# A change to a kernel

A Trainium2 kernel in Tile. Each change is traced through the code before it is run; then its result is given, and at the end why.

## The reference

~~~python
import numpy as np
import jax
import jax.numpy as jnp
def _softmax(x, axis=-1):
    return jax.nn.softmax(x, axis=axis)
def _gelu(x):
    return jax.nn.gelu(x, approximate=True)
def _silu(x):
    return jax.nn.silu(x)
def _sigmoid(x):
    return jax.nn.sigmoid(x)
def _layernorm(x, axis=-1, eps=1e-05):
    m = jnp.mean(x, axis=axis, keepdims=True)
    v = jnp.var(x, axis=axis, keepdims=True)
    return (x - m) / jnp.sqrt(v + eps)
def _scatter_add(tgt, idx, src, axis=0):
    return tgt.at[idx].add(src)
def _segment_sum(src, seg, n):
    return jax.ops.segment_sum(src, seg, n)
kernel_name = 'mk_flamingo_gated_d1_seqx_r2_88a314'
def setup_inputs(seed: int=0):
    np.random.seed(seed)
    _w = jnp.asarray
    def _rec_inputs():
        import jax
        import jax.numpy as jnp
        _rk = jax.random.key(seed)
        x = 7.22e-05 + 1 * jax.random.normal(jax.random.fold_in(_rk, 1), (4, 2048, 512), jnp.float32)
        _lenS = 2048 - jax.random.randint(jax.random.fold_in(_rk, 7), (4,), 0, max(1, 2048 // 4) + 1, jnp.int32)
        _lenS2 = 128 - jax.random.randint(jax.random.fold_in(_rk, 8), (4,), 0, max(1, 128 // 4) + 1, jnp.int32)
        _ctx_1024P = jax.random.normal(jax.random.fold_in(_rk, 11), (4, 16, 512), jnp.float32)
        _ctx_1024c = jax.random.dirichlet(jax.random.fold_in(_rk, 511), 0.3 * jnp.ones((16,), jnp.float32), (4, 128))
        _ctx_1024t = jnp.einsum('bsk,bkd->bsd', _ctx_1024c, _ctx_1024P)
        _ctx_1024t = _ctx_1024t * jax.lax.rsqrt(jnp.mean(jnp.square(_ctx_1024t)) + 1e-12) * 0.953939
        ctx_1024 = -1.52775e-05 + 0.999936 * (_ctx_1024t + 0.3 * jax.random.normal(jax.random.fold_in(_rk, 611), (4, 128, 512), jnp.float32))
        _g = jax.random.normal(jax.random.fold_in(_rk, 9001), (2, 1), jnp.float32)
        _g = jnp.sign(_g) * jnp.maximum(jnp.abs(_g), 1.0) + (_g == 0) * 1.0
        g_xattn = _g[0]
        g_ffn = _g[1]
        return (x, ctx_1024, g_xattn, g_ffn)
    x, ctx_1024, g_xattn, g_ffn = _rec_inputs()
    def _L0_xattn_setup():
        import jax, jax.numpy as jnp
        import numpy as np
        HIDDEN = 512
        key = jax.random.key(seed)
        ks = jax.random.split(key, 8)
        s = 1.0 / np.sqrt(HIDDEN)
        return {'query': jax.random.normal(ks[0], (8, 512, HIDDEN), dtype=jnp.float32), 'ref': jax.random.normal(ks[1], (8, 2048, HIDDEN), dtype=jnp.float32), 'Wq': jax.random.normal(ks[2], (HIDDEN, HIDDEN), dtype=jnp.float32) * s, 'bq': jax.random.normal(ks[3], (HIDDEN,), dtype=jnp.float32) * s, 'Wk': jax.random.normal(ks[4], (HIDDEN, HIDDEN), dtype=jnp.float32) * s, 'bk': jax.random.normal(ks[5], (HIDDEN,), dtype=jnp.float32) * s, 'Wv': jax.random.normal(ks[6], (HIDDEN, HIDDEN), dtype=jnp.float32) * s, 'bv': jax.random.normal(ks[7], (HIDDEN,), dtype=jnp.float32) * s}
    _L0_xattn_all = _L0_xattn_setup()
    _L0_xattn_in = {k: v for k, v in _L0_xattn_all.items() if k in ('Wq', 'bq', 'Wk', 'bk', 'Wv', 'bv')}
    del _L0_xattn_all
    def _L0_ffn_setup():
        import jax, jax.numpy as jnp
        import numpy as np
        D_MODEL = 512
        D_FF = 2048
        NUM_EXPERTS = 8
        B, N = (16, 512)
        key = jax.random.key(seed)
        ks = jax.random.split(key, 7)
        s_in = 1.0 / np.sqrt(D_MODEL)
        s_ff = 1.0 / np.sqrt(D_FF)
        return {'x': jax.random.normal(ks[0], (B, N, D_MODEL), dtype=jnp.float32), 'Wr': jax.random.uniform(ks[1], (D_MODEL, NUM_EXPERTS), jnp.float32, -s_in, s_in), 'br': jax.random.uniform(ks[2], (NUM_EXPERTS,), jnp.float32, -s_in, s_in), 'W1': jax.random.uniform(ks[3], (NUM_EXPERTS, D_MODEL, D_FF), jnp.float32, -s_in, s_in), 'b1': jax.random.uniform(ks[4], (NUM_EXPERTS, D_FF), jnp.float32, -s_in, s_in), 'W2': jax.random.uniform(ks[5], (NUM_EXPERTS, D_FF, D_MODEL), jnp.float32, -s_ff, s_ff), 'b2': jax.random.uniform(ks[6], (NUM_EXPERTS, D_MODEL), jnp.float32, -s_ff, s_ff)}
    _L0_ffn_all = _L0_ffn_setup()
    _L0_ffn_in = {k: v for k, v in _L0_ffn_all.items() if k in ('Wr', 'br', 'W1', 'b1', 'W2', 'b2')}
    del _L0_ffn_all
    return {'x': x, 'ctx_1024': ctx_1024, 'g_xattn': g_xattn, 'g_ffn': g_ffn, 'L0_xattn_Wq': _L0_xattn_in['Wq'], 'L0_xattn_bq': _L0_xattn_in['bq'], 'L0_xattn_Wk': _L0_xattn_in['Wk'], 'L0_xattn_bk': _L0_xattn_in['bk'], 'L0_xattn_Wv': _L0_xattn_in['Wv'], 'L0_xattn_bv': _L0_xattn_in['bv'], 'L0_ffn_Wr': _L0_ffn_in['Wr'], 'L0_ffn_br': _L0_ffn_in['br'], 'L0_ffn_W1': _L0_ffn_in['W1'], 'L0_ffn_b1': _L0_ffn_in['b1'], 'L0_ffn_W2': _L0_ffn_in['W2'], 'L0_ffn_b2': _L0_ffn_in['b2']}
def reference(x, ctx_1024, g_xattn, g_ffn, L0_xattn_Wq, L0_xattn_bq, L0_xattn_Wk, L0_xattn_bk, L0_xattn_Wv, L0_xattn_bv, L0_ffn_Wr, L0_ffn_br, L0_ffn_W1, L0_ffn_b1, L0_ffn_W2, L0_ffn_b2):
    import jax
    import jax.numpy as jnp
    def _L0_xattn_ref(query, ref, Wq, bq, Wk, bk, Wv, bv):
        import jax, jax.numpy as jnp
        import numpy as np
        HIDDEN = 512
        norm_fact = 1.0 / np.sqrt(HIDDEN).astype(np.float32)
        Q = query @ Wq + bq
        K = ref @ Wk + bk
        V = ref @ Wv + bv
        scores = jnp.einsum('bqh,bkh->bqk', Q, K)
        attn = jax.nn.softmax(scores, axis=-1) * norm_fact
        return jnp.einsum('bqk,bkh->bqh', attn, V)
    def _L0_ffn_ref(x, Wr, br, W1, b1, W2, b2):
        import jax, jax.numpy as jnp
        import numpy as np
        D_MODEL = 512
        D_FF = 2048
        NUM_EXPERTS = 8
        B, N = (16, 512)
        scores = jnp.einsum('bh,he->be', x.mean(axis=1), Wr) + br
        top1 = jnp.argmax(scores, axis=-1)
        w1 = W1[top1]
        c1 = b1[top1]
        w2 = W2[top1]
        c2 = b2[top1]
        h = jax.nn.relu(jnp.einsum('bnh,bhf->bnf', x, w1) + c1[:, None, :])
        out = jnp.einsum('bnf,bfh->bnh', h, w2) + c2[:, None, :]
        return out
    x = x + jnp.tanh(g_xattn[0]) * _L0_xattn_ref(_layernorm(x, axis=-1), ctx_1024, L0_xattn_Wq, L0_xattn_bq, L0_xattn_Wk, L0_xattn_bk, L0_xattn_Wv, L0_xattn_bv)
    x = x + jnp.tanh(g_ffn[0]) * _L0_ffn_ref(_layernorm(x, axis=-1), L0_ffn_Wr, L0_ffn_br, L0_ffn_W1, L0_ffn_b1, L0_ffn_W2, L0_ffn_b2)
    return x
_drawn_inputs = setup_inputs
def setup_inputs(seed=0):
    import zlib
    import numpy as np
    out = dict(_drawn_inputs(seed))
    spreads = {}
    factors = {'L0_xattn_bq': 22.725,
     'L0_xattn_bk': 64.0,
     'L0_xattn_bv': 38.444,
     'L0_ffn_b1': 5.918,
     'L0_ffn_b2': 4.733}
    for name, (base, spread) in spreads.items():
        noise = np.random.default_rng([zlib.crc32(name.encode()), seed]).standard_normal(out[name].shape)
        drawn = base * np.exp(spread * noise) if base else spread * noise
        out[name] = jnp.asarray(drawn.astype(out[name].dtype))
    for name, factor in factors.items():
        out[name] = (out[name] * factor).astype(out[name].dtype)
    return out
~~~

## The kernel

This version passes the check below. Parts that the changes do not touch are left out, as marked.

~~~python
from contextlib import ExitStack
import numpy as np
import concourse.bacc as bacc
import concourse.bass as bass
import concourse.tile as tile
from concourse import mybir
from concourse.bass_utils import run_bass_kernel_spmd
from concourse.masks import make_identity
F32 = mybir.dt.float32
I32 = mybir.dt.int32
AF = mybir.ActivationFunctionType
ALU = mybir.AluOpType
AX = mybir.AxisListType
PSUM = bass.MemoryType.PSUM
# ... lines 15 to 26 stand in the diff
        return v.reshape(-1, P).T
    return {
        "x": x,
        "xT": x.reshape(B, NB, P, 4, KC, P).transpose(0, 1, 5, 4, 3, 2),
        "cxT": cx.reshape(B, -1, KC, P).transpose(3, 0, 2, 1),
        "g_x": i["g_xattn"],
        "g_f": i["g_ffn"],
        "WqT": inner(i["L0_xattn_Wq"].T),
        "Wk": inner(i["L0_xattn_Wk"]),
        "Wv": inner(i["L0_xattn_Wv"]),
        "bqk": np.concatenate([columns(i["L0_xattn_bq"]), columns(i["L0_xattn_bk"])], 1),
# ... lines 38 to 46 stand in the diff
    nc = tc.nc
    B, N, H = x.shape
    S = cxT.shape[3]
    E, FF = W1.shape[0], b1.shape[2] * P
# ... lines 51 to 58 stand in the diff
    const = pool("const", 1)
    small = pool("small", 2)
    dram = pool("dram", 1, space=DRAM)
    def rows(t, b, blk):
        return t[b, blk * TB : (blk + 1) * TB, :].rearrange("(p s) h -> p s h", s=4)
    ident = const.tile([P, P], F32, name="ident")
    make_identity(nc, ident)
# ... lines 66 to 68 left out
    gf = const.tile([P, 1], F32, name="gf")
    wr = const.tile([P, KC, E], F32, name="wr")
    brb = const.tile([P, E], F32, name="brb")
    cq = const.tile([P, B * S], F32, name="cq")
    bqk_t = const.tile([P, 2 * KC], F32, name="bqk_t")
    with nc.allow_non_contiguous_dma(reason="small constants"):
        nc.scalar.dma_start(gx, g_x.partition_broadcast(P))
        nc.scalar.dma_start(gf, g_f.partition_broadcast(P))
        nc.scalar.dma_start(bqk_t, bqk)
        nc.scalar.dma_start(brb, br.partition_broadcast(P))
        nc.scalar.dma_start(wr, Wr)
    nc.scalar.activation(gx, gx, AF.Tanh)
    nc.scalar.activation(gf, gf, AF.Tanh)
    nc.vector.tensor_scalar(gx, gx, float(1.0 / np.sqrt(H).astype(np.float32)), None, ALU.mult)
    iota_e = const.tile([P, E], F32, name="iota_e")
# ... lines 84 to 100 stand in the diff
        xt = xp.tile([P, 4, H], F32, tag="x", name=f"x_{b}_{blk}")
        nc.sync.dma_start(xt, rows(x, b, blk))
        yield
        def statistics():
            mv = small.tile([P, 4, 2], F32, tag="mv", name="mv", bufs=4)
            for t in range(4):
                st = small.tile([P, 6], F32, tag="st", name="st", bufs=4)
                nc.vector.bn_stats(st, xt[:, t, :])
                nc.vector.bn_aggr(mv[:, t, :], st)
                if t % 2:
                    yield
            rstd = small.tile([P, 4], F32, tag="rstd", name="rstd", bufs=4)
            ve = small.tile([P, 4], F32, tag="ve", name="ve", bufs=4)
            nc.vector.tensor_scalar(ve, mv[:, :, 1], EPS, None, ALU.add)
            nc.gpsimd.tensor_tensor(rstd, ve, mhalf, ALU.pow)
            return mv, rstd
        _, rstd = yield from statistics()
        psc = ps_a.tile([P, 4, S], F32, tag="pa", name="psc")
        sc = wk.tile([P, 4, S], F32, tag="wk", name="sc")
        for t in range(4):
# ... lines 121 to 129 left out
            if t % 2:
                yield
        nmax = small.tile([P, 4], F32, tag="nmax", name="nmax", bufs=4)
        ssum = small.tile([P, 4], F32, tag="ssum", name="ssum", bufs=4)
        nc.vector.tensor_reduce(nmax, sc, AX.X, ALU.max, negate=True)
        for t in range(4):
            nc.scalar.activation(
                sc[:, t, :], sc[:, t, :], AF.Exp,
                bias=nmax[:, t : t + 1], accum_out=ssum[:, t : t + 1],
            )
        coef = small.tile([P, 4], F32, tag="coef", name="coef", bufs=4)
        nc.vector.reciprocal(coef, ssum)
        nc.vector.tensor_scalar(coef, coef, gx, None, ALU.mult)
        yield
        pp = ps_t.tile([P, TB], F32, tag="pt", name="pp")
        for t in range(4):
            nc.tensor.transpose(pp[:, t * P : (t + 1) * P], sc[:, t, :], ident)
        pT = wk.tile([P, TB], F32, tag="wk", name="pT")
        nc.scalar.copy(pT, pp)
        yield
        for t in range(4):
            pav = ps_a.tile([P, H], F32, tag="pa", name="pav")
            nc.tensor.matmul(pav, lhsT=pT[:, t * P : (t + 1) * P], rhs=Vb, start=True, stop=True)
# ... lines 153 to 164 stand in the diff
                bias=shift[:, t : t + 1], scale=rstd[:, t : t + 1],
            )
            if t % 2:
# ... lines 168 to 174 stand in the diff
                nc.tensor.transpose(
                    pt[:, t * P : (t + 1) * P], z[:, t, kc * P : (kc + 1) * P], ident
                )
            nc.scalar.activation(
                zT[:, kc, :], pt, AF.Copy, accum_out=zsum[b][:, kc, blk : blk + 1]
            )
            if kc % 2:
                yield
        nc.sync.dma_start(z2d[b, blk], zT)
        yield
# ... lines 185 to 192 stand in the diff
        M0 = sp.tile([P, KC, S], F32, name="M0")
        V0 = sp.tile([P, H], F32, name="V0")
        MV[0] = (M0, V0)
        ctxT0 = sp.tile([P, 1, KC, S], F32, name="ctxT0")
        ctxTr = sp.tile([P, B - 1, KC, S], F32, name="ctxTr")
        w = {name: sp.tile([P, KC, H], F32, name=f"w{name}") for name in ("k", "q", "v")}
        nc.sync.dma_start(ctxT0, cxT[:, 0:1])
        nc.sync.dma_start(w["k"], Wk)
        nc.sync.dma_start(w["q"], WqT)
        bvb = sp.tile([P, H], F32, name="bvb")
        with nc.allow_non_contiguous_dma(reason="bias"):
            nc.scalar.dma_start(bvb, bv.partition_broadcast(P))
        bqb = sp.tile([P, KC, P], F32, name="bqb")
        nc.vector.tensor_copy(bqb, bqk_t[:, 0:KC].unsqueeze(2).to_broadcast([P, KC, P]))
        streams = [attention(0, blk, pools) for blk in range(NBLK)]
        next(streams[0])
        nc.sync.dma_start(w["v"], Wv)
        nc.sync.dma_start(ctxTr, cxT[:, 1:B])
        for m in range(KC):
            st = small.tile([P, 6], F32, tag="st", name="st", bufs=4)
            mq = small.tile([P, 2], F32, tag="mq", name="mq", bufs=2)
# ... lines 214 to 218 left out
        def keys(cT, n, KT, M, pc_out):
# ... lines 220 to 238 left out
            pc = ps_k.tile([P, n * S], F32, tag="pk", name="pc")
            for m in range(KC):
                nc.tensor.matmul(
                    pc, lhsT=bqb[:, m, :], rhs=KT[:, m, :], start=m == 0, stop=m == KC - 1
                )
            nc.scalar.copy(pc_out, pc)
        def values(cT, V):
            pv = ps_k.tile([P, H], F32, tag="pk", name="pv")
# ... lines 247 to 250 left out
            nc.vector.tensor_tensor(V, pv, bvb, ALU.add)
        KT0 = sp.tile([P, KC, S], F32, name="KT0")
        keys(ctxT0, 1, KT0, lambda kc: M0[:, kc : kc + 1, :], cq[:, 0:S])
        values(ctxT0[:, 0], V0)
        live = list(streams)
        skew = 4
        step = 0
        while any(live):
            for i, g in enumerate(live):
                if g is not None and step >= skew * i and next(g, StopIteration) is StopIteration:
                    live[i] = None
            step += 1
        KTr = sp.tile([P, KC, (B - 1) * S], F32, name="KTr")
        Ms = sp.tile([P, B - 1, KC, S], F32, name="Ms")
        keys(ctxTr, B - 1, KTr, lambda kc: Ms[:, :, kc, :], cq[:, S : B * S])
        Vs = sp.tile([P, B - 1, H], F32, name="Vs")
        for b in range(1, B):
            values(ctxTr[:, b - 1], Vs[:, b - 1, :])
            nc.scalar.dma_start(Md[b], Ms[:, b - 1, :, :])
# ... lines 270 to 295 stand in the diff
        for kc in range(KC):
            nc.tensor.matmul(
                pr, lhsT=zb[:, kc, :], rhs=wr[:, kc, :], start=kc == 0, stop=kc == KC - 1
            )
        sc = small.tile([P, E], F32, tag="rsc", name="rsc")
        nc.vector.tensor_tensor(sc, pr, brb, ALU.add)
        top = small.tile([P, 1], F32, tag="top", name="top")
        nc.vector.tensor_reduce(top, sc, AX.X, ALU.max)
        key = small.tile([P, E], F32, tag="key", name="key")
        nc.vector.tensor_scalar(key, sc, top, float(E), ALU.is_lt, ALU.mult)
        nc.vector.tensor_tensor(key, key, iota_e, ALU.add)
        e = small.tile([P, 1], F32, tag="e", name="e")
        nc.vector.tensor_reduce(e, key, AX.X, ALU.min)
        ei = small.tile([P, 1], I32, tag="ei", name="ei")
# ... lines 310 to 568 stand in the diff
        nc.sync.dma_start(Mb, Md[b])
        nc.sync.dma_start(Vb, Vd[b])
        MV[b] = (Mb, Vb)
# ... lines 572 to 606 stand in the diff
    for name, a in layouts({k: np.asarray(v) for k, v in inputs.items()}).items():
        a = np.ascontiguousarray(a)
        arrays[f"in_{name}_dram"] = a
        args.append(
            nc.dram_tensor(
                f"in_{name}_dram", a.shape, mybir.dt.from_np(a.dtype), kind="ExternalInput"
# ... lines 613 to 615 left out
    args.append(nc.dram_tensor("out_0_dram", shape, F32, kind="ExternalOutput").ap())
# ... lines 617 to 621 left out
~~~

## The check

Each version is built for the chip and then run in the instruction-level simulator with its race detector on. The run must end, and the outputs must be finite and agree with the reference within bounds. A version can fail by a data race, a semaphore race, a deadlock, NaN or inf, wrong values, a read of memory that it has not written, or a refusal by the build. The simulator fills memory that was never written with NaN and refuses most reads of bytes that still belong to an earlier tile. Tile gives a tile its slot at its first write; tiles of one tag take their slots in the order in which the code first writes them, while other ready work may be reordered; a deadlock over slots is found when the kernel is built. The race detector takes semaphore waits and drains, with what follows from them, as order. Queue order serves between TensorE's matmuls and transposes, except in the row-tile case below; on another engine it does not order a compute instruction's write after an earlier compute instruction's read, whatever the distance. It also counts as data races, when nothing orders them, two engines on one PSUM bank and 32-partition quadrant, reads included; two matmuls from different row tiles of one tiling mode into one bank and quadrant; and two Pool instructions in which different Q7 cores both read or both write the same 16 partitions, the cores being counted from each operand's start partition. A wait on an engine's compute instruction covers its earlier compute instructions. Most reads of SBUF or PSUM bytes last written under another tensor's name are refused, padding included.

## Change 1, to the kernel above

~~~diff
--- before.py
+++ after.py
@@ -15,12 +15,25 @@
 DRAM = bass.MemoryType.DRAM
 P = 128
 EPS = 1e-5
+BLOCKS = ((0, 0), (1, 0), (1, 1), (0, 1))
+RIGHT = {1: 0, 2: 1, 3: 2, 7: 3, 4: 4, 5: 5, 6: 6}
+LEFT = {1: 0, 7: 1, 2: 2, 4: 3, 5: 4, 6: 5, 3: 6}
 def layouts(i):
     x, cx = i["x"], i["ctx_1024"]
     B, N, H = x.shape
     KC, NB = H // P, N // (4 * P)
     W1, W2 = i["L0_ffn_W1"], i["L0_ffn_W2"]
     E, _, FF = W1.shape
+    w1 = W1.reshape(E, 2, 2, P, 2, 2, 2, 2, P)
+    w2 = W2.reshape(E, 2, 2, 2, 2, P, 2, 2 * P)
+    w1 = np.stack(
+        [
+            np.stack([w1[:, j, v, :, :, l, m].transpose(0, 2, 3, 1, 4) for v, m in BLOCKS], 4)
+            for j, l in BLOCKS
+        ],
+        4,
+    )
+    w2 = np.stack([w2[:, :, j, :, :, :, l].transpose(0, 1, 2, 4, 3, 5) for j, l in BLOCKS], 4)
     def inner(w):
         return w.reshape(KC, P, -1).transpose(1, 0, 2)
     def columns(v):
@@ -38,9 +51,9 @@
         "bv": i["L0_xattn_bv"],
         "Wr": inner(i["L0_ffn_Wr"]),
         "br": i["L0_ffn_br"],
-        "W1": W1.reshape(E, 2, 2, P, 2, 4, 2 * P).transpose(0, 5, 1, 4, 3, 2, 6),
+        "W1": w1,
         "b1": i["L0_ffn_b1"].reshape(E, -1, P).transpose(0, 2, 1),
-        "W2": W2.reshape(E, 2, FF // 2 // P, P, 2, H // 2).transpose(0, 1, 4, 3, 2, 5),
+        "W2": w2,
         "b2": i["L0_ffn_b2"],
     }
 def flamingo(tc, ctx, x, xT, cxT, g_x, g_f, WqT, Wk, Wv, bqk, bv, Wr, br, W1, b1, W2, b2, out):
@@ -51,8 +64,8 @@
     KC, FC = H // P, FF // P
     TB = 4 * P
     NBLK = N // TB
-    NG = 4
-    F2, H2, T2_ = FF // 2, H // 2, TB // 2
+    NF = N // (2 * TB)
+    Q = 2 * P
     assert S == P and H == 512 and FF == 2048
     def pool(name, bufs, stack=ctx, **kw):
         return stack.enter_context(tc.tile_pool(name=name, bufs=bufs, **kw))
@@ -84,17 +97,24 @@
     ii = small.tile([P, E], I32, tag="iota", name="ii")
     nc.gpsimd.iota(ii, [[1, E]], base=0, channel_multiplier=0)
     nc.vector.tensor_copy(iota_e, ii)
-    x1d, z2d, Md, Vd = {}, {}, {}, {}
+    x1d, y1d, z2d, Md, Vd = {}, {}, {}, {}, {}
+    W1d, W2d = {}, {}
     for b in range(B):
         Md[b] = dram.tile([P, KC, S], F32, name=f"Md_{b}")
         Vd[b] = dram.tile([P, H], F32, name=f"Vd_{b}")
         for blk in range(NBLK):
             x1d[b, blk] = dram.tile([P, 4, H], F32, name=f"x1d_{b}_{blk}")
+            y1d[b, blk] = dram.tile([P, 4, H], F32, name=f"y1d_{b}_{blk}")
             z2d[b, blk] = dram.tile([P, KC, TB], F32, name=f"z2d_{b}_{blk}")
+        for fh in range(2):
+            for p in range(7):
+                W1d[b, fh, p] = dram.tile([P, 2, 7, P], F32, name=f"W1d_{b}_{fh}_{p}")
+            for p in range(3, 7):
+                W2d[b, fh, p] = dram.tile([P, 4, Q], F32, name=f"W2d_{b}_{fh}_{p}")
     zsum = {}
     MV = {}
     def attention(b, blk, pools):
-        xp, xTp, zp, zTp, wk, ps_t, ps_a = pools
+        xp, xTp, wk, ps_t, ps_a = pools
         Mb, Vb = MV[b]
         xTt = xTp.tile([P, KC, TB], F32, tag="xT", name=f"xT_{b}_{blk}")
         nc.sync.dma_start(xTt, xT[b, blk].rearrange("p c t q -> p c (t q)"))
@@ -153,12 +173,13 @@
             nc.vector.scalar_tensor_tensor(
                 xt[:, t, :], pav, coef[:, t : t + 1], xt[:, t, :], ALU.mult, ALU.add
             )
-            yield
-        nc.sync.dma_start(x1d[b, blk], xt)
+            if t % 2:
+                nc.sync.dma_start(x1d[b, blk][:, t - 1 : t + 1, :], xt[:, t - 1 : t + 1, :])
+            yield
         mv, rstd = yield from statistics()
         shift = small.tile([P, 4], F32, tag="shift", name="shift", bufs=4)
         nc.vector.scalar_tensor_tensor(shift, mv[:, :, 0], -1.0, rstd, ALU.mult, ALU.mult)
-        z = zp.tile([P, 4, H], F32, tag="z", name=f"z_{b}_{blk}")
+        z = xt
         for t in range(4):
             nc.scalar.activation(
                 z[:, t, :], xt[:, t, :], AF.Identity,
@@ -168,7 +189,7 @@
                 yield
         if blk == 0:
             zsum[b] = small.tile([P, KC, NBLK], F32, tag="zsum", name=f"zsum_{b}", bufs=2)
-        zT = zTp.tile([P, KC, TB], F32, tag="zT", name=f"zT_{b}_{blk}")
+        zT = xTp.tile([P, KC, TB], F32, tag="xT", name=f"zT_{b}_{blk}")
         for kc in range(KC):
             pt = ps_t.tile([P, TB], F32, tag="pt", name="pt")
             for t in range(4):
@@ -185,8 +206,7 @@
     with ExitStack() as first:
         sp = pool("setup", 1, first)
         pools = (
-            pool("x0", 4, first), pool("xT0", 3, first), pool("z0", 2, first),
-            pool("zT0", 2, first), pool("wk0", 6, first),
+            pool("x0", 4, first), pool("xT0", 5, first), pool("wk0", 6, first),
             pool("ps_t0", 3, first, space=PSUM), pool("ps_a0", 3, first, space=PSUM),
         )
         ps_k = pool("ps_k", 2, first, space=PSUM)
@@ -270,26 +290,26 @@
             nc.scalar.dma_start(Vd[b], Vs[:, b - 1, :])
     mvp = pool("mvp", 1)
     pools = (
-        pool("xp", 1), pool("xTp", 1), pool("zp", 1), pool("zTp", 1), pool("wk", 2),
-        pool("ps_t", 2, space=PSUM), pool("ps_a", 1, space=PSUM),
+        pool("xp", 1), pool("xTp", 1), pool("wk", 2),
+        pool("ps_t", 1, space=PSUM), pool("ps_a", 1, space=PSUM),
     )
-    ps_a = pools[6]
-    ps_f = pool("ps_f", 5, space=PSUM)
-    w1p = pool("w1p", 13)
-    w2p = pool("w2p", 1)
+    ps_a = pools[4]
+    ps_f = pool("ps_f", 6, space=PSUM)
+    w1p = pool("w1p", 5)
+    w2p = pool("w2p", 2)
+    stp = pool("stp", 1)
     hp = pool("hp", 1)
-    ztp = pool("ztp", 1)
-    sp = pool("sp", 1)
-    xrp = pool("xrp", 1)
-    tmp = pool("tmp", 2)
+    zp = pool("zp", 1)
+    xrp = pool("xrp", 2)
+    rp = pool("rp", 1)
+    cp_ = pool("cp", 4)
+    s7p = pool("s7p", 2)
     expert = {}
-    W2ops = {}
-    W1ops = {}
     def route(b):
         zm = small.tile([P, KC], F32, tag="zm", name="zm")
         nc.vector.tensor_reduce(zm, zsum[b], AX.X, ALU.add)
         nc.vector.tensor_scalar(zm, zm, 1.0 / N, None, ALU.mult)
-        zb = pools[4].tile([P, KC, P], F32, tag="wk", name="zb")
+        zb = pools[2].tile([P, KC, P], F32, tag="wk", name="zb")
         nc.vector.tensor_copy(zb, zm.unsqueeze(2).to_broadcast([P, KC, P]))
         yield
         pr = ps_a.tile([P, E], F32, tag="pa", name="pr")
@@ -310,259 +330,357 @@
         nc.vector.tensor_copy(ei, e)
         ev = nc.sync.value_load(ei[0:1, 0:1], min_val=0, max_val=E - 1)
         b1T = small.tile([P, FC], F32, tag="b1T", name="b1T", bufs=2)
-        b2g = small.tile([P, H], F32, tag="b2g", name="b2g", bufs=2)
-        with nc.allow_non_contiguous_dma(reason="biases"):
+        with nc.allow_non_contiguous_dma(reason="bias"):
+            nc.sync.dma_start(b1T, b1[bass.ds(ev, 1)].rearrange("e p c -> p (e c)"))
+        expert[b] = [ev, b1T, None]
+        yield
+    def bias2(b):
+        b2g = small.tile([P, H], F32, tag="b2g", name="b2g", bufs=1)
+        with nc.allow_non_contiguous_dma(reason="bias"):
+            nc.sync.dma_start(b2g, b2[bass.ds(expert[b][0], 1), :].to_broadcast([P, H]))
+        nc.gpsimd.tensor_tensor(b2g, b2g, gf.to_broadcast([P, H]), ALU.mult)
+        expert[b][2] = b2g
+    def outer_sums(eng, base, tt, ops=(0, 1, 2, 3)):
+        b11, b21, b22, b12 = (base[:, i] for i in range(4))
+        t4, t1, t2 = (tt[:, i] for i in range(3))
+        for i in ops:
+            o, l, r = ((t1, b12, b11), (t2, b22, t1), (t4, b21, t2), (b12, b22, b12))[i]
+            eng.tensor_tensor(o, l, r, ALU.subtract)
+            yield
+    def inner_sums(eng, b, fh, pc, src, lo, n, slot):
+        new = stp.tile([P, 3, 4, P], F32, tag="new", name="new")
+        b11, b21, b22, b12 = (src[:, lo : lo + n, i, :] for i in range(4))
+        t3, t4, t1, t2 = (new[:, 0:n, i, :] for i in range(4))
+        for o, l, r in ((t1, b12, b11), (t2, b22, t1), (t4, b21, t2), (t3, b22, b12)):
+            eng.tensor_tensor(o, l, r, ALU.subtract)
+            yield
+        for i in range(n):
+            d = W1d[b, fh, slot + i]
+            nc.sync.dma_start(d[:, pc, 0:3, :], src[:, lo + i, 0:3, :])
+            nc.sync.dma_start(d[:, pc, 3:7, :], new[:, i])
+    def w1_base(b, fh, pc, t):
+        nc.sync.dma_start(
+            t, W1[bass.ds(expert[b][0], 1), fh, pc].rearrange("e p o i c -> p (e o) i c")
+        )
+    def stage_w1(b, fh, eng):
+        for pc in range(2):
+            base = stp.tile([P, 4, 4, P], F32, tag="base", name="base")
+            tt = stp.tile([P, 3, 4, P], F32, tag="tt", name="tt")
+            w1_base(b, fh, pc, base)
+            yield
+            yield from outer_sums(eng, base, tt)
+            yield from inner_sums(eng, b, fh, pc, base, 0, 3, 0)
+            yield from inner_sums(eng, b, fh, pc, base, 3, 1, 3)
+            yield from inner_sums(eng, b, fh, pc, tt, 0, 3, 4)
+    def stage_w1_first(eng):
+        base = [hp.tile([P, 4, 4, P], F32, tag=f"h{i}", name=f"base{i}") for i in (11, 12)]
+        tt = [hp.tile([P, 3, 4, P], F32, tag=f"h{i}", name=f"tt{i}") for i in (21, 22)]
+        for pc in range(2):
+            w1_base(0, 0, pc, base[pc])
+        for m in (1, 2, 6, 7, 4, 5, 3):
+            i = RIGHT[m]
+            for pc in range(2):
+                if m == 6:
+                    yield from outer_sums(eng, base[pc], tt[pc])
+                src, lo = (base[pc], i) if i < 4 else (tt[pc], i - 4)
+                yield from inner_sums(eng, 0, 0, pc, src, lo, 1, i)
+    def stage_w2(b, fh, eng):
+        for kp in range(2):
+            base = stp.tile([P, 4, 2 * Q], F32, tag="base", name="base2")
+            tt = stp.tile([P, 3, 2 * Q], F32, tag="tt", name="tt2")
             nc.sync.dma_start(
-                b1T, b1[bass.ds(ev, 1)].rearrange("e p c -> p (e c)")
-            )
-            nc.sync.dma_start(b2g, b2[bass.ds(ev, 1), :].to_broadcast([P, H]))
-        nc.vector.tensor_scalar(b2g, b2g, gf, None, ALU.mult)
-        expert[b] = (ev, b1T, b2g)
-        yield
-    todo, late = [], []
-    def w1_load(n, i):
-        if n >= B * NBLK * NG:
+                base, W2[bass.ds(expert[b][0], 1), fh, kp].rearrange("e p o k c -> p (e o) (k c)")
+            )
+            yield
+            yield from outer_sums(eng, base, tt)
+            for p in range(3, 7):
+                src = base[:, 3] if p == 3 else tt[:, p - 4]
+                nc.sync.dma_start(
+                    W2d[b, fh, p][:, 2 * kp : 2 * kp + 2, :].rearrange("p k c -> p (k c)"), src
+                )
+    def stage(b, eng):
+        for fh in range(2):
+            yield from stage_w1(b, fh, eng)
+            yield from stage_w2(b, fh, eng)
+    ORDER = (1, 2, 6, 7, 4, 5, 3)
+    ORDER2 = (1, 7, 6, 2, 4, 5, 3)
+    NS = B * NF * 2
+    W1t, W2t = {}, {}
+    def w1_load(n):
+        s, i = divmod(n, 7)
+        if s >= NS:
             return
-        b, g = n // (NBLK * NG), n % NG
-        if b not in expert:
-            todo.append((n, i))
+        b, fh = s // (2 * NF), s % 2
+        for c in range(2):
+            t = w1p.tile([P, 7, P], F32, tag="w1", name="w1")
+            nc.sync.dma_start(t, W1d[b, fh, RIGHT[ORDER[i]]][:, c])
+            W1t[n, c] = t
+    def w2_load(n):
+        s, i = divmod(n, 14)
+        if s >= NS:
             return
-        ev = expert[b][0]
-        for j in range(2):
-            t = w1p.tile([P, 2, 2 * P], F32, tag="w1", name=f"w1_{i}{j}")
-            nc.sync.dma_start(t, W1[bass.ds(ev, 1), g, i, j].rearrange("e p c f -> p (e c) f"))
-            W1ops.setdefault(n, {})[i, j] = t
-    def flush():
-        again = list(todo)
-        todo.clear()
-        for n, i in again:
-            w1_load(n, i)
-        for n in late:
-            w1_combine(n)
-        late.clear()
-    def combine(eng, new, b11, b12, b21, b22):
-        t1, t2, t4 = new("t1"), new("t2"), new("t4")
-        eng.tensor_tensor(t1, b12, b11, ALU.subtract)
-        eng.tensor_tensor(t2, b22, t1, ALU.subtract)
-        eng.tensor_tensor(b12, b22, b12, ALU.subtract)
-        eng.tensor_tensor(t4, b21, t2, ALU.subtract)
-        return {1: b11, 2: b21, 3: b22, 4: t4, 5: t1, 6: t2, 7: b12}
-    def w1_combine(n):
-        if n >= B * NBLK * NG:
-            return
-        if n not in W1ops:
-            late.append(n)
-            return
-        q = W1ops[n]
-        W1ops[n] = combine(
-            nc.gpsimd, lambda nm: w1p.tile([P, 2, 2 * P], F32, tag="w1", name=f"w1{nm}"),
-            q[0, 0], q[0, 1], q[1, 0], q[1, 1],
-        )
-    def w2_load(b, i, j):
-        ev = expert[b][0]
-        t = w2p.tile([P, FC // 2, H2], F32, tag=f"w2_{i}{j}", name=f"w2_{i}{j}")
-        nc.sync.dma_start(
-            t, W2[bass.ds(ev, 1), i, j].rearrange("e p c h -> p (e c) h")
-        )
-        W2ops.setdefault(b, {})[i, j] = t
-    def w2_combine(b):
-        q = W2ops[b]
-        b11, b12, b21, b22 = q[0, 0], q[0, 1], q[1, 0], q[1, 1]
-        t1, t2, t4 = (
-            w2p.tile([P, FC // 2, H2], F32, tag=f"w2{nm}", name=f"w2{nm}")
-            for nm in ("t1", "t2", "t4")
-        )
-        W2ops[b] = {1: b11, 2: b21, 3: b22, 4: t4, 5: t1, 6: t2, 7: b12}
-        for c in range(0, FC // 2, 2):
-            s = slice(c, c + 2)
-            nc.gpsimd.tensor_tensor(t1[:, s], b12[:, s], b11[:, s], ALU.subtract)
-            nc.gpsimd.tensor_tensor(t2[:, s], b22[:, s], t1[:, s], ALU.subtract)
-            yield
-            nc.gpsimd.tensor_tensor(b12[:, s], b22[:, s], b12[:, s], ALU.subtract)
-            nc.gpsimd.tensor_tensor(t4[:, s], b21[:, s], t2[:, s], ALU.subtract)
-            yield
-    def chain(bank, left, right, cols, ks, fresh):
-        for c in range(cols):
+        b, fh, p = s // (2 * NF), s % 2, RIGHT[ORDER2[i % 7]]
+        t = w2p.tile([P, 4, Q], F32, tag="w2", name="w2")
+        if p < 3:
+            nc.sync.dma_start(
+                t.rearrange("p (a k) c -> p a k c", a=2),
+                W2[bass.ds(expert[b][0], 1), fh, :, :, p].rearrange(
+                    "e a p k c -> p (e a) k c"
+                ),
+            )
+        else:
+            nc.sync.dma_start(t, W2d[b, fh, p])
+        W2t[n] = t
+    def chain(bank, left, right, ks, fresh):
+        for c in range(2):
             for k in range(ks):
                 nc.tensor.matmul(
                     bank[:, c, :], lhsT=left(k, c), rhs=right(k, c),
-                    start=fresh and c == 0 and k == 0, stop=c == cols - 1 and k == ks - 1,
+                    start=fresh and c == 0 and k == 0, stop=c == 1 and k == ks - 1,
                     skip_group_check=True,
                 )
                 yield
-    def run(gen):
-        for _ in gen:
-            pass
     def bank(name):
-        return ps_f.tile([P, 2, 2 * P], F32, tag="pf", name=name)
-    def temp(name, bufs=None):
-        return tmp.tile([P, 2, 2 * P], F32, tag=name, name=name, bufs=bufs)
-    zleft = {}
-    def z_load(b, blk):
-        zt = ztp.tile([P, KC, TB], F32, tag="zt", name=f"zt_{b}_{blk}")
-        nc.sync.dma_start(zt, z2d[b, blk])
-        zleft[b, blk] = zt
-    def z_combine(b, blk):
-        zt = zleft[b, blk]
-        a11, a12 = zt[:, 0:2, 0:T2_], zt[:, 2:4, 0:T2_]
-        a21, a22 = zt[:, 0:2, T2_:TB], zt[:, 2:4, T2_:TB]
-        s1, s2, s4 = (sp.tile([P, 2, T2_], F32, tag=f"s{i}", name=f"s{i}") for i in (1, 2, 4))
-        nc.vector.tensor_tensor(s1, a21, a22, ALU.add)
-        nc.vector.tensor_tensor(s2, s1, a11, ALU.subtract)
-        nc.vector.tensor_tensor(a21, a11, a21, ALU.subtract)
-        nc.vector.tensor_tensor(s4, a12, s2, ALU.subtract)
-        zleft[b, blk] = {1: a11, 2: a12, 3: s4, 4: a22, 5: s1, 6: s2, 7: a21}
-    def ffn(b, blk):
-        ev, b1T, b2g = expert[b]
-        A = zleft.pop((b, blk))
-        xr = xrp.tile([P, 4, H], F32, tag="xr", name=f"xr_{b}_{blk}")
-        nc.sync.dma_start(xr, x1d[b, blk])
-        h = {
-            ij: hp.tile([P, FC // 2, T2_], F32, tag=f"h{ij}", name=f"h{ij}")
-            for ij in ("11", "12", "21", "22")
-        }
-        hS = hp.tile([P, FC // 2, T2_], F32, tag="hS", name="hS")
-        n0 = (b * NBLK + blk) * NG
-        w2 = w2_combine(b) if blk == 0 else iter(())
-        for g in range(NG):
-            n = n0 + g
-            Bt = W1ops.pop(n)
-            pr = [0]
-            def product(bk, m, fresh):
-                run(chain(
-                    bk, lambda k, c: Bt[m][:, k, c * P : (c + 1) * P],
-                    lambda k, c: A[m][:, k, :], 2, 2, fresh,
-                ))
-                if pr[0] == 1:
-                    w1_combine(n + 1)
-                elif pr[0] in (2, 5):
-                    next(w2, None)
-                if pr[0] == 3:
-                    w1_load(n + 2, 0)
-                elif pr[0] == 6:
-                    w1_load(n + 2, 1)
-                pr[0] += 1
-            def relu(dst, src, j):
-                for c in range(2):
-                    f = j * (FC // 2) + 2 * g + c
-                    nc.scalar.activation(
-                        dst[:, 2 * g + c, :], src[:, c, :], AF.Relu, bias=b1T[:, f : f + 1]
+        return ps_f.tile([P, 2, Q], F32, tag="pf", name=name)
+    def inner(product, copied, summed, done):
+        t = {}
+        def m1():
+            t["X"] = bank("X")
+            product(t["X"], 1, True)
+            t["Y"] = bank("Y")
+            nc.scalar.copy(t["Y"], t["X"])
+        def m7():
+            t["Q"] = bank("Q")
+            product(t["Q"], 7, True)
+            t["s7"] = copied(t["Q"])
+        def m6():
+            product(t["Y"], 6, False)
+            nc.scalar.copy(t["Q"], t["Y"])
+        def m2():
+            product(t["X"], 2, False)
+            done(11, t["X"])
+        def m5():
+            product(t["Y"], 5, False)
+            summed(22, t["s7"], t["Y"])
+        def m4():
+            product(t["Q"], 4, False)
+            summed(21, t["s7"], t["Q"])
+        def m3():
+            product(t["Y"], 3, False)
+            done(12, t["Y"])
+        return {1: m1, 2: m2, 3: m3, 4: m4, 5: m5, 6: m6, 7: m7}
+    Zs = {}
+    def z_prepare(b, blk):
+        z = {}
+        for m, i, j in ((1, 0, 0), (2, 0, 1), (7, 1, 0), (4, 1, 1)):
+            z[m] = zp.tile([P, 7, Q], F32, tag=f"z{m}", name=f"z{m}")
+            nc.sync.dma_start(
+                z[m][:, 0:4, :],
+                z2d[b, 2 * blk + i][:, 2 * j : 2 * j + 2, :].rearrange("p c (i q) -> p (c i) q", i=2),
+            )
+        for m in (5, 6, 3):
+            z[m] = zp.tile([P, 7, Q], F32, tag=f"z{m}", name=f"z{m}")
+        Zs[b, blk] = z
+        yield
+        def level2(m):
+            a = [z[m][:, i, :] for i in range(7)]
+            for o, l, r, op in (
+                (4, 1, 3, ALU.add), (5, 4, 0, ALU.subtract),
+                (1, 0, 1, ALU.subtract), (6, 2, 5, ALU.subtract),
+            ):
+                nc.vector.tensor_tensor(a[o], a[l], a[r], op)
+        def level1(o, l, r, op):
+            nc.vector.tensor_tensor(z[o][:, 0:4, :], z[l][:, 0:4, :], z[r][:, 0:4, :], op)
+        level1(5, 7, 4, ALU.add)
+        yield
+        level1(6, 5, 1, ALU.subtract)
+        level2(5)
+        yield
+        level1(7, 1, 7, ALU.subtract)
+        level2(1)
+        yield
+        level1(3, 2, 6, ALU.subtract)
+        level2(2)
+        yield
+        for m in (6, 7, 4, 3):
+            level2(m)
+            yield
+    h = {}
+    def ffn1(b, blk, fh):
+        s = (b * NF + blk) * 2 + fh
+        b1T = expert[b][1]
+        z = Zs[b, blk]
+        for ij in (11, 12, 21, 22):
+            h[ij] = hp.tile([P, 4, TB], F32, tag=f"h{ij}", name=f"h{ij}")
+        r, u = {}, {}
+        def relu(ij, j, src):
+            v, m = divmod(j - 11, 10)
+            f = fh * 8 + (ij % 10 - 1) * 4 + 2 * m
+            for c in range(2):
+                nc.scalar.activation(
+                    h[ij][:, 2 * m + c, v * Q : (v + 1) * Q], src[:, c, :], AF.Relu,
+                    bias=b1T[:, f + c : f + c + 1],
+                )
+        def ctile():
+            return cp_.tile([P, 2, Q], F32, tag="c", name="c")
+        def sums(m, j, v, eng, own=None):
+            if m == 2:
+                c = own or ctile()
+                eng.tensor_tensor(c, r[j], v, ALU.add)
+                relu(11, j, c)
+            elif m == 6:
+                eng.tensor_tensor(r[j], r[j], v, ALU.add)
+            elif m == 7:
+                u[j] = rp.tile([P, 2, Q], F32, tag=f"u{j}", name=f"u{j}")
+                eng.tensor_tensor(u[j], r[j], v, ALU.add)
+            elif m == 4:
+                c = own or ctile()
+                eng.tensor_tensor(c, u[j], v, ALU.add)
+                relu(21, j, c)
+            elif m == 5:
+                eng.tensor_tensor(u[j], u[j], v, ALU.add)
+                eng.tensor_tensor(r[j], r[j], v, ALU.add)
+                relu(22, j, u[j])
+            else:
+                c = own or ctile()
+                eng.tensor_tensor(c, r[j], v, ALU.add)
+                relu(12, j, c)
+        def group(i):
+            m = ORDER[i]
+            n = s * 7 + i
+            wt = [W1t.pop((n, c)) for c in range(2)]
+            def product(bk, q, fresh):
+                for _ in chain(
+                    bk, lambda k, c: wt[c][:, RIGHT[q], :], lambda k, c: z[m][:, LEFT[q], :],
+                    1, fresh,
+                ):
+                    pass
+            def copied(v):
+                t = s7p.tile([P, 2, Q], F32, tag="s7", name="s7")
+                nc.scalar.copy(t, v)
+                return t
+            def first(j):
+                r[j] = rp.tile([P, 2, Q], F32, tag=f"r{j}", name=f"r{j}")
+                return r[j]
+            def summed(j, a, v):
+                c = first(j) if m == 1 else ctile()
+                nc.vector.tensor_tensor(c, a, v, ALU.add)
+                if m != 1:
+                    sums(m, j, c, nc.gpsimd, c)
+            def done(j, v):
+                if m == 1:
+                    nc.scalar.copy(first(j), v)
+                else:
+                    sums(m, j, v, nc.vector)
+            return inner(product, copied, summed, done)
+        last = None
+        for i in range(8):
+            cur = group(i) if i < 7 else None
+            for k, (who, m) in enumerate((
+                (cur, 1), (last, 5), (cur, 7), (last, 4), (cur, 6), (last, 3), (cur, 2)
+            )):
+                if who:
+                    who[m]()
+                    yield
+                if k == 5:
+                    if i == 6:
+                        for c in range(4):
+                            nc.vector.tensor_tensor(
+                                h[21][:, c, :], h[11][:, c, :], h[21][:, c, :], ALU.subtract
+                            )
+                    w1_load(s * 7 + i + 2)
+            last = cur
+    def ffn2(b, blk, fh):
+        s = (b * NF + blk) * 2 + fh
+        b2g = expert[b][2]
+        hS = hp.tile([P, 4, TB], F32, tag="hS", name="hS")
+        A = {1: h[11], 2: h[12], 7: h[21], 5: hS, 4: h[22], 6: hS, 3: h[12]}
+        xr = {}
+        def tokens(t, i, cp):
+            return t[b, 2 * blk + i][:, 2 * cp : 2 * cp + 2, :]
+        def load(cp):
+            for i in range(2):
+                xr[cp, i] = xrp.tile([P, 2, H], F32, tag=f"xr{i}", name="xr", bufs=1)
+                nc.sync.dma_start(xr[cp, i], tokens(y1d if fh else x1d, i, cp))
+                if not fh:
+                    nc.gpsimd.tensor_tensor(
+                        xr[cp, i], xr[cp, i], b2g.unsqueeze(1).to_broadcast([P, 2, H]), ALU.add
                     )
-            X, Y, Z, V = bank("X"), bank("Y"), bank("Z"), bank("V")
-            product(X, 1, True)
-            r1 = temp("r1")
-            nc.scalar.copy(r1, X)
-            yield
-            product(Y, 6, True)
-            u2 = temp("u2")
-            nc.vector.tensor_tensor(u2, r1, Y, ALU.add)
-            yield
-            product(Z, 7, True)
-            u3 = temp("u3", 1)
-            nc.vector.tensor_tensor(u3, u2, Z, ALU.add)
-            yield
-            product(V, 5, True)
-            c22 = temp("c")
-            nc.vector.tensor_tensor(c22, u3, V, ALU.add)
-            relu(h["22"], c22, 1)
-            yield
-            product(X, 2, False)
-            relu(h["11"], X, 0)
-            yield
-            product(Z, 4, False)
-            c21 = temp("c")
-            nc.vector.tensor_tensor(c21, u2, Z, ALU.add)
-            relu(h["21"], c21, 0)
-            yield
-            product(V, 3, False)
-            c12 = temp("c")
-            nc.vector.tensor_tensor(c12, u2, V, ALU.add)
-            relu(h["12"], c12, 1)
-            sl = slice(2 * g, 2 * g + 2)
-            nc.vector.tensor_tensor(hS[:, sl, :], h["21"][:, sl, :], h["22"][:, sl, :], ALU.add)
-            nc.vector.tensor_tensor(
-                h["21"][:, sl, :], h["11"][:, sl, :], h["21"][:, sl, :], ALU.subtract
-            )
-            yield
-        nc.gpsimd.tensor_tensor(xr, xr, b2g.unsqueeze(1).to_broadcast([P, 4, H]), ALU.add)
-        run(w2)
-        Bt = W2ops[b]
-        A = {1: h["11"], 2: h["12"], 7: h["21"], 5: hS, 4: h["22"], 6: hS, 3: h["12"]}
-        last = blk == NBLK - 1
-        def product(bk, m, fresh):
-            i = 0
-            for _ in chain(
-                bk, lambda k, c: A[m][:, k, c * P : (c + 1) * P],
-                lambda k, c: Bt[m][:, k, :], 2, FC // 2, fresh,
-            ):
-                i += 1
-                if i % 4 == 0 and i < FC:
-                    yield
-        def part(i, j):
-            return xr[:, 2 * i : 2 * i + 2, j * H2 : (j + 1) * H2]
-        def result(eng, i, j, v):
-            eng.scalar_tensor_tensor(part(i, j), v, gf, part(i, j), ALU.mult, ALU.add)
-        def store(i):
-            nc.sync.dma_start(rows(out, b, blk)[:, 2 * i : 2 * i + 2, :], xr[:, 2 * i : 2 * i + 2, :])
-        X, Z = bank("X2"), bank("Z2")
-        yield from product(X, 1, True)
-        r1 = temp("r1")
-        nc.scalar.copy(r1, X)
-        if last and b + 1 < B:
-            w2_load(b + 1, 0, 0)
-        yield
-        yield from product(X, 2, False)
-        result(nc.vector, 0, 0, X)
-        if last and b + 1 < B:
-            w2_load(b + 1, 1, 0)
-        yield
-        if not last:
-            z_load(b, blk + 1)
-        elif b + 1 < B:
-            z_load(b + 1, 0)
-        yield from product(Z, 7, True)
-        a = temp("u3", 1)
-        nc.vector.tensor_tensor(a, r1, Z, ALU.add)
-        if last and b + 1 < B:
-            w2_load(b + 1, 0, 1)
-        yield
-        V = bank("V2")
-        yield from product(V, 5, True)
-        q = temp("c")
-        nc.vector.tensor_tensor(q, a, V, ALU.add)
-        hf = FC // 4
-        for s in (slice(0, hf), slice(hf, 2 * hf)):
-            nc.vector.tensor_tensor(hS[:, s, :], hS[:, s, :], h["11"][:, s, :], ALU.subtract)
-            nc.vector.tensor_tensor(
-                h["12"][:, s, :], h["12"][:, s, :], hS[:, s, :], ALU.subtract
-            )
-        yield
-        yield from product(Z, 4, False)
-        if not last:
-            z_combine(b, blk + 1)
-        elif b + 1 < B:
-            z_combine(b + 1, 0)
-        yield
-        Y = bank("Y2")
-        yield from product(Y, 6, True)
-        u2 = temp("u2")
-        nc.vector.tensor_tensor(u2, r1, Y, ALU.add)
-        d = temp("c")
-        nc.vector.tensor_tensor(d, u2, Z, ALU.add)
-        result(nc.vector, 1, 0, d)
-        d = temp("c")
-        nc.vector.tensor_tensor(d, q, Y, ALU.add)
-        result(nc.vector, 1, 1, d)
-        store(1)
-        yield
-        yield from product(V, 3, False)
-        d = temp("c")
-        nc.vector.tensor_tensor(d, u2, V, ALU.add)
-        result(nc.vector, 0, 1, d)
-        store(0)
-        if last and b + 1 < B:
-            w2_load(b + 1, 1, 1)
-        yield
+        def store(cp, i):
+            if fh:
+                nc.sync.dma_start(
+                    rows(out, b, 2 * blk + i)[:, 2 * cp : 2 * cp + 2, :], xr[cp, i]
+                )
+            else:
+                nc.sync.dma_start(tokens(y1d, i, cp), xr[cp, i])
+        def s2(cp):
+            cs = slice(cp * Q, (cp + 1) * Q)
+            for k in (slice(0, 2), slice(2, 4)):
+                nc.vector.tensor_tensor(
+                    hS[:, k, cs], h[22][:, k, cs], h[21][:, k, cs], ALU.subtract
+                )
+        def s41(cp):
+            cs = slice(cp * Q, (cp + 1) * Q)
+            for k in (slice(0, 2), slice(2, 4)):
+                nc.vector.tensor_tensor(hS[:, k, cs], hS[:, k, cs], h[11][:, k, cs], ALU.add)
+        def group(cp):
+            def product(bk, q, fresh):
+                n = s * 14 + cp * 7 + ORDER2.index(q)
+                wt = W2t.pop(n)
+                w2_load(n + 2)
+                for _ in chain(
+                    bk, lambda k, c: A[q][:, k, cp * Q + c * P : cp * Q + (c + 1) * P],
+                    lambda k, c: wt[:, k, :], 4, fresh,
+                ):
+                    pass
+            def add(j, v):
+                i, m = divmod(j - 11, 10)
+                o = xr[cp, i][:, :, m * Q : (m + 1) * Q]
+                nc.vector.scalar_tensor_tensor(o, v, gf, o, ALU.mult, ALU.add)
+            def copied(v):
+                t = s7p.tile([P, 2, Q], F32, tag="s7", name="s7")
+                nc.scalar.copy(t, v)
+                add(21, t)
+                add(22, t)
+                return t
+            return inner(product, copied, lambda j, a, v: add(j, v), add)
+        cur = group(0)
+        load(0)
+        s2(0)
+        for cp in range(2):
+            cs = slice(cp * Q, (cp + 1) * Q)
+            nxt = group(1) if cp == 0 else None
+            if cp == 0:
+                cur[1]()
+                yield
+            cur[7]()
+            yield
+            cur[6]()
+            yield
+            cur[2]()
+            for k in (slice(0, 2), slice(2, 4)):
+                nc.vector.tensor_tensor(
+                    h[12][:, k, cs], h[12][:, k, cs], hS[:, k, cs], ALU.subtract
+                )
+                nc.vector.tensor_tensor(hS[:, k, cs], hS[:, k, cs], h[11][:, k, cs], ALU.add)
+            yield
+            cur[4]()
+            if cp == 0:
+                s2(1)
+            yield
+            cur[5]()
+            store(cp, 1)
+            yield
+            if cp == 0:
+                pass
+            cur[3]()
+            store(cp, 0)
+            yield
+            if nxt:
+                load(1)
+                nxt[1]()
+                yield
+            cur = nxt
     def ahead(b):
         Mb = mvp.tile([P, KC, S], F32, tag="M", name=f"M_{b}")
         Vb = mvp.tile([P, H], F32, tag="V", name=f"V_{b}")
@@ -572,35 +690,76 @@
         for blk in range(NBLK):
             yield from attention(b, blk, pools)
         yield from route(b)
-        flush()
-    for _ in route(0):
-        pass
+    for _ in range(6):
+        bk = bank("begin")
+        nc.tensor.matmul(
+            bk.rearrange("p a q -> p (a q)"), lhsT=ident, rhs=cq, start=True, stop=True
+        )
+    def run(gen):
+        for _ in gen:
+            pass
+    run(route(0))
+    bias2(0)
+    run(stage_w1_first(nc.vector))
     for n in range(2):
-        w1_load(n, 0)
-        w1_load(n, 1)
-    z_load(0, 0)
-    z_combine(0, 0)
-    w1_combine(0)
-    for i in range(2):
-        for j in range(2):
-            w2_load(0, i, j)
+        w1_load(n)
+    run(z_prepare(0, 0))
+    run(stage_w2(0, 0, nc.gpsimd))
+    rest = iter(())
+    def second_half():
+        yield from stage_w1(0, 1, nc.gpsimd)
+        yield from stage_w2(0, 1, nc.gpsimd)
+    staged = second_half()
     for b in range(B):
+        if b:
+            bias2(b)
         slow = ahead(b + 1) if b + 1 < B else None
         if b == 0:
             for _ in range(6):
                 next(slow)
-        for blk in range(NBLK):
-            for step, _ in enumerate(ffn(b, blk)):
-                if slow is None:
-                    continue
-                if step < 28:
-                    go = step % 3 != 2 if blk == NBLK - 1 else step % 5 in (0, 2)
-                else:
-                    go = step % 4 != 3
-                if go:
-                    next(slow, None)
-                if blk == NBLK - 1 and step == 27:
-                    run(slow)
+        clock = [0.0, 0.0, 0.0]
+        def tick(dt, b=b, clock=clock):
+            nonlocal slow, staged
+            clock[0] += dt
+            if staged is not None:
+                while clock[1] < clock[0]:
+                    clock[1] += 1.4
+                    if next(staged, StopIteration) is StopIteration:
+                        staged = None
+                        break
+            if slow is not None:
+                while clock[2] < clock[0]:
+                    clock[2] += 3.3
+                    if next(slow, StopIteration) is StopIteration:
+                        slow = None
+                        staged = stage(b + 1, nc.gpsimd)
+                        clock[1] = clock[0]
+                        break
+        for blk in range(NF):
+            for fh in range(2):
+                s = (b * NF + blk) * 2 + fh
+                prep = iter(())
+                for i, _ in enumerate(ffn1(b, blk, fh)):
+                    if i == 44:
+                        for n in range(2):
+                            w2_load(s * 14 + n)
+                    tick(0.87)
+                if fh:
+                    if blk + 1 < NF:
+                        prep = z_prepare(b, blk + 1)
+                    elif b + 1 < B:
+                        prep = z_prepare(b + 1, 0)
+                for i, _ in enumerate(ffn2(b, blk, fh)):
+                    if i == 8 and fh:
+                        pass
+                    next(prep, None)
+                    tick(3.46)
+                run(prep)
+                if blk == NF - 1 and fh == 1:
+                    for g in (slow, staged):
+                        if g is not None:
+                            run(g)
+                    slow = None
 def kernel(**inputs):
     nc = bacc.Bacc("TRN2", target_bir_lowering=False, num_devices=1)
     arrays, args = {}, []
~~~

### Trace

1. Hunks in order.
 - Constants and `layouts`: BLOCKS, RIGHT, LEFT; W1 becomes a 7-D array, W2 is stacked by blocks.
 - Header: NF = 2048 // 1024 = 2, Q = 256.
 - DRAM tiles: `y1d`, `W1d` [P,2,7,P] per (b, fh, slot), `W2d` for slots 3 to 6.
 - Attention: x1d is stored in two halves, z is xt in place, zT moves to tag xT.
 - First pools: xT0 has 5 slots, z0 and zT0 go.
 - Second pools: ps_t 1, ps_a 1, ps_f 6, w1p 5, w2p 2, zp 1, xrp 2, new stp, rp, cp, s7p.
 - Route: `bias2` is split off.
 - Staging generators `stage_w1`, `stage_w1_first`, `stage_w2`.
 - Loads, `inner`, `z_prepare`, `ffn1`, `ffn2`.
 - Driver: six "begin" matmuls, then `tick` paces `staged` and `slow`.

2. Layout of W1. The reshape has dims E, j, v, P, fh, l, m, c, P. Indexing j, v, l, m and `transpose(0, 2, 3, 1, 4)` gives (E, fh, c, P, P). Two stacks at axis 4 give (E, fh, c, P, outer 4, inner 4, P). `W1[ds, fh, pc]` leaves e p o i c, which matches `base` [P,4,4,P]. BLOCKS places b11, b21, b22, b12 in 0 to 3, as `outer_sums` unpacks them. Slots 4, 5, 6 hold t4, t1, t2, as RIGHT says. The layout agrees.

3. Algebra. `z2d` viewed as (c i) gives a11, a21, a12, a22 in slots 0 to 3, and LEFT maps 7 to 1 and 2 to 2. `level2` forms s1 in 4, s2 in 5, a11-a21 in 1, s4 in 6. `level1` runs on slots 0:4 before `level2` overwrites slot 1 of any operand it uses. In `inner`, X = P1+P2, Y = P1+P6, Q = P1+P6+P4, and s7 supplies P7; these are the old sums. In `ffn2`, h21 becomes h11-h21, hS is first h22-h21', used by product 6, and then gains h11 for product 5. No error here.

4. PSUM bits. `nc.scalar.copy(t["Y"], t["X"])` seeds a bank, then product 6 runs with start False. The Trainium skill's PSUM page says such a matmul adds onto engine-written data where the bit is set. Every fresh product writes all 512 columns of its bank, and the "begin" matmuls write 512 columns in six tiles, one per ps_f slot if the pool hands out each slot once. Subject to that, the bits are set. Live banks in `ffn1` peak at five: the last group's Y and Q with the current X, Y and Q. Six slots suffice; total banks 1 + 1 + 6 = 8.

5. Space, second phase, bytes per partition: mvp 4096, xp 8192, xTp 8192, wk 4096, w1p 5×3584 = 17920, w2p 8192, stp 8192+6144+6144 = 20480, hp 5×8192 = 40960, zp 7×7168 = 50176, xrp 8192, rp 8×2048 = 16384, cp 8192, s7p 4096. The sum is 199168. The usable figure is about 208 KiB = 212992, so 13824 remain. const (ident 512, cq 2048, small ones) and small (b2g 2048, others mostly 32-byte slots) take roughly 7000 as far as printed. It fits.

6. Attention in place. The activation writes z over xt while the half-stores read xt; Tile tracks that as a write after a read and places the wait. xTp with one slot takes zT after xT's last matmul. That closes. `z_prepare(b + 1, 0)` starts in the last `ffn2`, at about 316 on the clock; attention takes about 18 yields a block, near 78 steps at 3.3, so z2d is traced by about 257.

7. Staging against loading for W1d[0, 1, ·]. The question is whether `w1_load` for s = 1 is traced after its writers. `stage_w1_first` writes only fh = 0. For fh = 1 the sole writer is `staged = second_half()`, not advanced before the loop; only `tick` advances it.
 - Yields of `stage_w1`, pc = 0: 1 after the base load, 4 in `outer_sums`, 3 × 4 in `inner_sums`; 17 in all. The DMAs of an `inner_sums` come after its fourth yield.
 - pc = 1: yield 18 after the load, 19 to 22 outer, 23 to 26 the first inner. The DMAs of slots 0 to 2 for pc = 1 are therefore traced in call 27.

8. Loading side. `w1_load(s * 7 + i + 2)` runs at k == 5. For s = 0, i = 5 it is n = 7, so s = 1, i = 0, b = 1 // 4 = 0, fh = 1, slot RIGHT[1] = 0. Yields before it: 4 for i = 0, 7 each for i = 1 to 4, making 32, then k = 0 to 5, making 38. Each yield is followed by `tick(0.87)`, so clock[0] = 33.06. `while clock[1] < clock[0]: clock[1] += 1.4` makes 24 calls (23 × 1.4 = 32.2, 24 × 1.4 = 33.6). Call 24 lies in pc = 1's first `inner_sums`, before its DMAs.

9. Consequence. `nc.sync.dma_start(t, W1d[...][:, c])` with c = 0 reads bytes stored in call 10. With c = 1 it reads W1d[0, 1, 0][:, 1], which nothing has yet written; its writer is traced three calls later, and Tile's ordering can only place that write after the read. W1t[7, 1] is used in `group(0)` of s = 1 and is not reloaded. No other line advances `staged` earlier: the pre-loop `next(slow)` calls touch attention only.

10. Neighbours. n = 8 loads at tick 45, clock 39.15, 28 calls: slot 1 was written in call 27, fine. n = 9 loads at i = 7, tick 49, clock 42.63, 31 calls: slot 6 of pc = 1 is traced in call 35, so that too reads unwritten bytes. It is loaded again at s = 1, i = 0, so only the first copy is bad. W2d[0, 1, 3] is loaded near clock 80, past its 45 calls. For b = 1, n = 28 loads near 306, and staging, started near 240 to 257, needs 38 more; that closes.

11. Weighing. The clocks are build-time arithmetic, so the early read occurs on every schedule. The DMA of W1d[0, 1, 0][:, 1] should be met first as a read of memory never written; NaN in the hidden values would be its later effect. Layout, sums, banks and space are expected to hold.

Verdict before the run: it reads memory that it has not written, or goes out of bounds (chance of passing: 9 in 100).

### Result

The version produced NaN or inf.

~~~text
NonfiniteError: W1d_0_1_0_113 has 114688 nan elements, 100%
~~~

## Trying a fix

Steps 7 to 9 found this fault: `W1d_0_1_0` is W1d[0, 1, 0], and 114688 = 128 × 7 × 128 fills its c = 1 half. Step 10's early n = 9 needs 35 calls, not 31. Priming `staged` before the loop supplies both deficits without changing later pacing.

~~~diff
--- before.py
+++ after.py
@@ -711,4 +711,6 @@
         yield from stage_w2(0, 1, nc.gpsimd)
     staged = second_half()
+    for _ in range(8):
+        next(staged)
     for b in range(B):
         if b:
~~~

Eight calls before the loop raise 24, 28 and 31 to 32, 36 and 39, against the required 27, 27 and 35, so all three early loads follow their writers. No tile or byte is added; the primed calls stop inside the first `inner_sums` and wait on nothing in the loop. The changed order could still upset slots, and the written-bits seeded by the six "begin" matmuls or a race may have been hidden. A pass is somewhat likelier than not. Chance of passing: 64 in 100.

The patched version passed the check.

The run confirms the cause and shows no second fault; the patched version was not run on a chip. The patch cures the fault: the reads of n = 7 and n = 9 now follow their writers. Of the three loads in the forecast only n = 7 and n = 9 came before their writers; n = 8, at 28 against 27, was in time before. Given up is pacing of those eight steps by `tick`. `tick`'s step of 1.4 could be lowered instead.

## Why change 1 failed

Two rules decide: in the check, memory never written holds NaN, and Tile orders a store that stands after a load of the same bytes in the program behind that load. Before the change `w1_load` read the input `W1` itself, which needs no writer in the program. By the code's order a chip would also be harmed: it would multiply by whatever DRAM held (not run).

The trace in hindsight. The forecast was right in its cause; steps 7 to 9 decided it.

Step 6, "near 78 steps": 4·18 + 2 = 74 yields, 6 of them spent beforehand, leave 68, likely, as lines 121 to 129 are left out. On that count, step 10, "near 240 to 257": staging for b = 1 starts at 224.77. Step 10, "near clock 80": W2d[0, 1, 3] is first loaded at 42.63 + 13·3.46 = 87.61. All three keep their conclusions. Step 3 places the change of h21 to h11-h21 in `ffn2`; the line stands in `ffn1`, under `if i == 6`, and the algebra is unchanged.

Step 11 and the verdict expected the fault to be reported as a read of memory never written, with NaN only as a later effect; it was reported as NaN, in the W1d bytes themselves. The second early read, n = 9, is still made twice in the patched version, now after its writer both times.

Step 4 guessed at slot hand-out and step 5 at const and small; the patched version keeps both and passes, which settles layout, sums and space for the check.

To carry over. When scratch is filled by a generator that other code advances at build time, count the calls made before each load of it, and compare them with the call that issues the last store of the slice read.
